# A change to a kernel

A Trainium2 kernel in Tile for eight cores. Each change is traced through the code before it is run; then its result is given, and at the end why.

## The inputs

From the reference program:

~~~python
kernel_name = 'mk_conv_seq_d2_conv_nchw64_9b43a4'
~~~

The reference program's inputs, by name, type and shape, before any split over the cores:

~~~text
x: bfloat16 [8, 64, 64, 64]
L0_conv_g_w: bfloat16 [32, 64]
L0_conv_g_b: bfloat16 [32]
L0_conv_theta_w: bfloat16 [32, 64]
L0_conv_theta_b: bfloat16 [32]
L0_conv_phi_w: bfloat16 [32, 64]
L0_conv_phi_b: bfloat16 [32]
L0_conv_W_w: bfloat16 [64, 32]
L0_conv_W_b: bfloat16 [64]
L0_conv_Wz1_w: bfloat16 [64, 32]
L0_conv_Wz1_b: bfloat16 [64]
L0_conv_mb: bfloat16 [32, 256]
L1_conv_weight: bfloat16 [64, 64]
~~~

## The kernel

This version passes the check below.

~~~python
import concourse.bass as bass
import concourse.tile as tile
from concourse import mybir
from concourse.masks import make_identity
BF = mybir.dt.bfloat16
F32 = mybir.dt.float32
AF = mybir.ActivationFunctionType
OP = mybir.AluOpType
C = 64
N = 4096
CI = 32
NT = 8
NJ = 32
G = 2
K2 = 85.0
DL = -95.0
def input_shard_spec():
    return {"x": (("core_a", "core_b", "hbm"), None, None, None)}
def kernel(tc, ins, outs):
    nc = tc.nc
    out = outs[0]
    groups = [list(range(8))]
    scale = float(CI) ** -0.5
    with (
        tc.sbuf_pool(name="const", bufs=1) as cp,
        tc.sbuf_pool(name="work", bufs=2) as wp,
        tc.sbuf_pool(name="epool", bufs=10) as ep,
        tc.psum_pool(name="ps", bufs=2) as ps,
        tc.psum_pool(name="pacc", bufs=1) as pacc,
        tc.psum_pool(name="pc", bufs=1) as pcp,
        tc.psum_pool(name="ptp", bufs=1) as ptp,
        tc.psum_pool(name="pm", bufs=1) as pm,
    ):
        xin = ins["x"].rearrange("b c h w -> (b c) (h w)")
        col = lambda n: ins[n].rearrange("(c o) -> c o", o=1)
        ttb = cp.tile([32, 65], BF, name="ttb")
        ppb = cp.tile([32, 65], BF, name="ppb")
        xq = cp.tile([128, N], BF, name="xq")
        nc.scalar.dma_start(out=ttb[:, 0:64], in_=ins["L0_conv_theta_w"][:, :])
        nc.sync.dma_start(out=ppb[:, 0:64], in_=ins["L0_conv_phi_w"][:, :])
        nc.scalar.dma_start(out=ttb[:, 64:65], in_=col("L0_conv_theta_b"))
        nc.sync.dma_start(out=xq[0:64, 0:512], in_=xin[:, 0:512])
        nc.scalar.dma_start(out=xq[0:64, 512:1024], in_=xin[:, 512:1024])
        nc.sync.dma_start(out=xq[0:64, 1024:2560], in_=xin[:, 1024:2560])
        mbc = cp.tile([32, 256], BF, name="mbc")
        nc.scalar.dma_start(out=ppb[:, 64:65], in_=col("L0_conv_phi_b"))
        nc.scalar.dma_start(out=mbc[:], in_=ins["L0_conv_mb"][:, :])
        nc.sync.dma_start(out=xq[0:64, 2560:4096], in_=xin[:, 2560:4096])
        wg = cp.tile([96, 64], BF, name="wg")
        gw = cp.tile([64, 32], BF, name="gw")
        vmb = cp.tile([128, 2, 33], BF, name="vmb")
        wwst = cp.tile([64, 64], BF, name="wwst")
        w1 = cp.tile([64, 64], BF, name="w1")
        bst = cp.tile([128, 8], BF, name="bst")
        nc.gpsimd.dma_start(out=wg[0:32, :], in_=ins["L0_conv_g_w"][:, :])
        nc.gpsimd.dma_start(out=wwst[:, 0:32], in_=ins["L0_conv_W_w"][:, :])
        nc.gpsimd.dma_start(out=wwst[:, 32:64], in_=ins["L0_conv_Wz1_w"][:, :])
        nc.sync.dma_start(out=w1[:], in_=ins["L1_conv_weight"][:, :])
        for r in range(2):
            nc.sync.dma_start(out=bst[r * 64:(r + 1) * 64, 2:3], in_=col("L0_conv_W_b"))
            nc.sync.dma_start(out=bst[r * 64:(r + 1) * 64, 3:4], in_=col("L0_conv_Wz1_b"))
        nc.sync.dma_start(out=bst[0:32, 4:5], in_=col("L0_conv_g_b"))
        warm = cp.tile([128, 1], F32, name="warm")
        nc.vector.memset(warm[:], 0.0)
        nc.scalar.activation(warm[:], warm[:], AF.Exp)
        nc.vector.memset(xq[64:128, 0:512], 1.0)
        nc.vector.memset(xq[64:128, 512:N], 1.0)
        lu = cp.tile([64, 128], BF, name="lu")
        kb = cp.tile([128, 256], BF, name="kb")
        U = cp.tile([128, N], BF, name="U")
        lb = cp.tile([32, 128], BF, name="lb")
        pw = pm.tile([128, 512], F32, name="pmt2", tag="pm")
        nc.tensor.matmul(pw[0:64, 0:65], ppb[:, 0:64], ttb[:], start=True, stop=True)
        nc.vector.tensor_copy(lu[:, 0:64], pw[0:64, 0:64])
        nc.vector.tensor_scalar(lu[:, 64:128], pw[0:64, 64:65].to_broadcast([64, 64]), 1.0 / 64, None, OP.mult)
        def u_step(t, p, eng):
            nc.tensor.matmul(p, lu[:], xq[0:64, t * 512:(t + 1) * 512], start=True, stop=True)
        def u_evac(t, p, eng):
            sl = slice(t * 512, (t + 1) * 512)
            if eng == "v":
                nc.vector.tensor_copy(U[:, sl], p)
            else:
                nc.scalar.copy(U[:, sl], p)
        ident = cp.tile([128, 128], BF, name="ident")
        make_identity(nc, ident[:])
        for k in range(0, 8, G):
            pt = ps.tile([128, G * 512], F32, name="st", tag="s")
            for b, t in enumerate(range(k, min(8, k + G))):
                u_step(t, pt[:, b * 512:(b + 1) * 512], None)
            for b, t in enumerate(range(k, min(8, k + G))):
                u_evac(t, pt[:, b * 512:(b + 1) * 512], "v" if t % 2 == 0 else "s")
        nc.vector.tensor_copy(lb[:, 0:64], ppb[:, 0:64])
        nc.vector.tensor_scalar(lb[:, 64:128], ppb[:, 64:65].to_broadcast([32, 64]), 1.0 / 64, None, OP.mult)
        pk = pm.tile([128, 512], F32, name="pmt2", tag="pm")
        nc.tensor.matmul(pk[:, 0:256], lb[:], mbc[:], start=True, stop=True)
        nc.vector.tensor_scalar(kb[:], pk[:, 0:256], scale, None, OP.mult)
        vg = cp.tile([128, NJ, 33], BF, name="vg")
        nc.gpsimd.memset(vg[:, :, 32:33], 1.0)
        nc.gpsimd.memset(vmb[:, :, 32:33], 1.0)
        mbT = pm.tile([128, 512], BF, name="pmt", tag="pm")
        nc.tensor.transpose(mbT[:, 0:32], mbc[:, 0:128], ident[0:32, 0:32])
        nc.tensor.transpose(mbT[:, 32:64], mbc[:, 128:256], ident[0:32, 0:32])
        nc.tensor.transpose(mbT[0:64, 64:128], wwst[:], ident[0:64, 0:64])
        nc.tensor.transpose(mbT[0:64, 128:160], wg[0:32, :], ident[0:32, 0:32])
        ww = cp.tile([64, 128], BF, name="ww")
        nc.vector.tensor_copy(gw[:], mbT[0:64, 128:160])
        nc.vector.tensor_copy(vmb[:, :, 0:32], mbT[:, 0:64].rearrange("p (k c) -> p k c", c=32))
        nc.vector.tensor_copy(ww[:, 0:64], mbT[0:64, 64:128])
        nc.vector.tensor_copy(ww[:, 64:128], mbT[0:64, 64:128])
        for h in range(2):
            pg = pm.tile([128, 512], F32, name="pmt2", tag="pm")
            for j in range(16):
                jj = h * 16 + j
                nc.tensor.matmul(pg[:, j * 32:(j + 1) * 32], xq[0:64, jj * 128:(jj + 1) * 128], gw[:], start=True, stop=True)
            nc.vector.tensor_copy(vg[:, h * 16:(h + 1) * 16, 0:32], pg[:].rearrange("p (j c) -> p j c", c=32))
        pb = pm.tile([128, 512], F32, name="pmt2", tag="pm")
        bf = cp.tile([128, 8], F32, name="bf")
        nc.tensor.matmul(pb[:, 0:1], ww[0:32, :], bst[0:32, 4:5], start=True, stop=True)
        nc.vector.tensor_add(bf[:, 2:3], bst[:, 2:3], bst[:, 3:4])
        nc.vector.tensor_add(bf[:, 3:4], bf[:, 2:3], pb[:, 0:1])
        zbias = bf[:, 3:4]
        ident2 = cp.tile([64, 128], BF, name="ident2")
        nc.gpsimd.tensor_copy(ident2[:, 0:64], ident[0:64, 0:64])
        nc.gpsimd.tensor_copy(ident2[:, 64:128], ident[0:64, 0:64])
        negone = cp.tile([64, 64], BF, name="negone")
        nc.gpsimd.memset(negone[:], -1.0 / 64)
        zd = cp.tile([128, N], BF, name="zd")
        zk = cp.tile([128, N], BF, name="zk")
        zq = cp.tile([128, N], BF, name="zq")
        nc.gpsimd.memset(zk[64:96, :], 1.0)
        nc.gpsimd.memset(zq[96:128, :], 1.0)
        sel = cp.tile([128, 1], BF, name="sel")
        nc.gpsimd.memset(sel[:], 0.0)
        nc.gpsimd.memset(sel[64:96, :], 1.0)
        wcol = cp.tile([128, NJ], F32, name="wcol")
        cacc = cp.tile([128, NT, 260], F32, name="cacc")
        vc = cp.tile([128, NJ, 65], BF, name="vc")
        nc.gpsimd.memset(vc[:, :, 64:65], 1.0)
        every = cp.tile([128, NT, 8, 256], BF, name="every")
        mine = cp.tile([128, NT, 256], BF, name="mine")
        bcol = cp.tile([128, 4], F32, name="bcol")
        nc.vector.memset(bcol[:, 0:1], K2)
        nc.vector.memset(bcol[:, 1:2], DL)
        nc.vector.memset(bcol[:, 2:3], 0.5 * (DL - K2))
        state = {}
        def scoresA(t, tiles):
            st = ps.tile([128, G * 512], F32, name="st", tag="s")
            qs = slice(t * 512, (t + 1) * 512)
            for b, (kind, j) in enumerate(tiles):
                o = st[:, b * 512:(b + 1) * 512]
                lhs = kb if kind == "b" else U
                nc.tensor.matmul(o, lhs[:, j * 128:(j + 1) * 128], xq[:, qs], start=True, stop=True)
            return st
        def scoresC(t, js, sym):
            st = ps.tile([128, G * 512], F32, name="st", tag="s")
            kk = 128 if sym else 96
            for b, j in enumerate(js):
                nc.tensor.matmul(st[:, b * 512:(b + 1) * 512], zk[0:kk, j * 128:(j + 1) * 128],
                                 zq[0:kk, t * 512:(t + 1) * 512], start=True, stop=True)
            return st
        def expo(st, n, bias=0.0):
            e = ep.tile([128, G * 512], BF, name="e", tag="e")
            nc.scalar.activation(e[:, 0:n * 512], st[:, 0:n * 512], AF.Exp, bias=bias)
            return e
        def pvA(t, e, tiles, last):
            first = t not in state
            if first:
                state[t] = pacc.tile([128, 512], F32, name="acc", tag="acc")
            acc = state[t]
            for b, (kind, j) in enumerate(tiles):
                for it in range(4):
                    off = it * 66 + (33 if kind == "b" else 0)
                    nc.tensor.matmul(acc[:, off:off + 33], e[:, b * 512 + it * 128: b * 512 + (it + 1) * 128],
                                     vmb[:, j, :] if kind == "b" else vg[:, j, :],
                                     start=first, stop=last and b == len(tiles) - 1, skip_group_check=True)
                    first = False
        def pvC(acc, e, js, first, last):
            for b, j in enumerate(js):
                for it in range(4):
                    nc.tensor.matmul(acc[:, it * 65:(it + 1) * 65], e[:, b * 512 + it * 128: b * 512 + (it + 1) * 128],
                                     vc[:, j, :], start=first, stop=last and b == len(js) - 1, skip_group_check=True)
                    first = False
        def epiA(t):
            acc = state[t]
            av = acc[:, 0:264].rearrange("p (i k c) -> p (i k) c", i=4, c=33)
            yy = wp.tile([128, 4, 64], BF, name="yy")
            YY = wp.tile([64, 512], BF, name="YY")
            zsq = wp.tile([64, 512], BF, name="zsq")
            qs = slice(t * 512, (t + 1) * 512)
            def s0():
                rl = wp.tile([128, 8, 1], F32, name="rl")
                nc.vector.reciprocal(rl[:], av[:, :, 32:33])
                nc.vector.tensor_tensor(yy[:].rearrange("p i (k c) -> p (i k) c", c=32), av[:, :, 0:32],
                                        rl[:].to_broadcast([128, 8, 32]), OP.mult)
            def s1():
                p = pm.tile([128, 512], BF, name="pmt", tag="pm")
                for it in range(4):
                    nc.tensor.transpose(p[0:64, it * 128:(it + 1) * 128], yy[:, it, :], ident[:])
                nc.vector.tensor_copy(YY[:], p[0:64, :])
            def s2():
                p = pm.tile([128, 512], F32, name="pmt2", tag="pm")
                nc.tensor.matmul(p[:], ww[:], YY[:], start=True, stop=False)
                nc.tensor.matmul(p[:], ident2[:], xq[0:64, qs], start=False, stop=True)
                nc.vector.tensor_scalar(zd[:, qs], p[:], zbias, None, OP.add)
                nc.gpsimd.tensor_copy(zk[0:64, qs], zd[0:64, qs])
                nc.gpsimd.tensor_copy(zq[0:64, qs], zd[0:64, qs])
                nc.vector.tensor_mul(zsq[:], zd[0:64, qs], zd[0:64, qs])
            def s3():
                p = pm.tile([128, 512], F32, name="pmt2", tag="pm")
                nc.tensor.matmul(p[64:128, :], negone[:], zsq[:], start=True, stop=True)
                nc.vector.tensor_copy(zq[64:96, qs], p[64:96, :])
                nc.vector.tensor_copy(zk[96:128, qs], p[96:128, :])
            def s4():
                p = pm.tile([128, 512], F32, name="pmt2", tag="pm")
                for it in range(4):
                    j = t * 4 + it
                    nc.tensor.matmul(p[:, it * 64:(it + 1) * 64], zd[0:64, j * 128:(j + 1) * 128], w1[:], start=True, stop=True)
                    nc.tensor.matmul(p[:, 256 + it:257 + it], zq[:, j * 128:(j + 1) * 128], sel[:], start=True, stop=True)
                nc.vector.tensor_copy(vc[:, t * 4:(t + 1) * 4, 0:64], p[:, 0:256].rearrange("p (j c) -> p j c", c=64))
                nc.scalar.activation(wcol[:, t * 4:(t + 1) * 4], p[:, 256:260], AF.Exp, bias=bcol[:, 2:3], scale=-0.5)
            return [s0, s1, s2, s3, s4]
        def epiC(t, acc, fresh):
            yo = wp.tile([128, 2, 2, 64], BF, name="yo")
            def s0():
                src = acc
                if not fresh:
                    src = wp.tile([128, 260], F32, name="csum")
                    nc.vector.tensor_tensor(src[:], acc[:, 0:260], cacc[:, t, :], OP.add)
                av = src[:, 0:260].rearrange("p (i c) -> p i c", c=65)
                rl = wp.tile([128, 4, 1], F32, name="rlc")
                nc.vector.reciprocal(rl[:], av[:, :, 64:65])
                for a in range(2):
                    nc.vector.tensor_tensor(yo[:, :, a, :], av[:, 2 * a:2 * a + 2, 0:64],
                                            rl[:, 2 * a:2 * a + 2].to_broadcast([128, 2, 64]), OP.mult)
            def s1():
                p = pm.tile([128, 512], BF, name="pmt", tag="pm")
                for h in range(2):
                    nc.tensor.transpose(p[:, h * 128:(h + 1) * 128], yo[:, h].rearrange("p a c -> p (a c)"), ident[:])
                for a in range(2):
                    pr = slice(a * 64, (a + 1) * 64)
                    nc.vector.tensor_tensor(mine[pr, t, :], p[pr, 0:256], zd[pr, t * 512 + a * 256: t * 512 + (a + 1) * 256], OP.add)
            def s2():
                with tc.collective(replica_groups=groups, shared_outs=[every[:, t]], sems=1) as cc:
                    (recv,) = cc.sems
                    inc = cc.remote_dma_broadcast_einops(every[:, t], mine[:, t], remote_sem=recv, repeat="R p f -> S p R f")
                    cc.wait_inc(recv, inc, acquire=[every[:, t]])
                ov = out.rearrange("r c h w -> c r (h w)")
                for a in range(2):
                    (nc.sync if a == 0 else nc.gpsimd).dma_start(
                        out=ov[:, :, t * 512 + a * 256: t * 512 + (a + 1) * 256], in_=every[a * 64:(a + 1) * 64, t])
            return [s0, s1, s2]
        LAG = 2
        agenda = {}
        def at(n, f):
            agenda.setdefault(n, []).append(f)
        def emit_A(n, t, g):
            tl = [("b", 0), ("b", 1)] + [("a", j) for j in range(NJ)]
            tiles = tl[g * G:(g + 1) * G]
            last = g == 16
            e = expo(scoresA(t, tiles), len(tiles))
            at(n + LAG, lambda: pvA(t, e, tiles, last))
            if last:
                for k, f in enumerate(epiA(t)):
                    at(n + LAG + k, f)
        csess = {}
        pairs = {}
        def emit_C(n, kind, t, u, half, first, last):
            js = [u * 4 + half * 2, u * 4 + half * 2 + 1]
            sym = kind == "sym"
            e = expo(scoresC(t, js, sym), 2, bias=bcol[:, 0:1] if sym else bcol[:, 1:2])
            d = e
            if sym:
                d = ep.tile([128, G * 512], BF, name="es", tag="es", bufs=4)
                for b, j in enumerate(js):
                    nc.vector.tensor_scalar(d[:, b * 512:(b + 1) * 512], e[:, b * 512:(b + 1) * 512],
                                            wcol[:, j:j + 1], wcol[:, j:j + 1], OP.mult, OP.mult)
            key = (kind == "rev", t, u if kind == "rev" else None)
            def direct():
                if first:
                    csess[key] = pcp.tile([128, 512], F32, name="accC", tag="accC")
                pvC(csess[key], d, js, first, last)
                if last:
                    if kind != "rev" and t < NT - 1:
                        nc.vector.tensor_copy(cacc[:, t, :], csess[key][:, 0:260])
            at(n + LAG + (1 if sym else 0), direct)
            if last and (kind == "rev" or t == NT - 1):
                def fin():
                    for k, f in enumerate(epiC(t, csess[key], kind != "rev")):
                        at(cur[0] + k, f) if k else f()
                at(n + LAG, fin)
            if sym:
                pairs.setdefault((t, u), []).append(e)
                if half == 1:
                    es = pairs[(t, u)]
                    et = ep.tile([128, 4, 512], BF, name="et", tag="et", bufs=3)
                    def trans(h):
                        pt = ptp.tile([128, 2, 512], BF, name="pT", tag="pT")
                        for i in range(2):
                            it = h * 2 + i
                            for jj in range(4):
                                nc.tensor.transpose(pt[:, i, jj * 128:(jj + 1) * 128],
                                                    es[jj // 2][:, (jj % 2) * 512 + it * 128:(jj % 2) * 512 + (it + 1) * 128], ident[:])
                        for i in range(2):
                            w = wcol[:, t * 4 + h * 2 + i: t * 4 + h * 2 + i + 1]
                            nc.vector.tensor_scalar(et[:, h * 2 + i, :], pt[:, i, :], w, w, OP.mult, OP.mult)
                    def pvt():
                        p = pm.tile([128, 512], F32, name="pmt2", tag="pm")
                        first = True
                        for it in range(4):
                            for jj in range(4):
                                nc.tensor.matmul(p[:, jj * 65:(jj + 1) * 65], et[:, it, jj * 128:(jj + 1) * 128],
                                                 vc[:, t * 4 + it, :], start=first, stop=it == 3, skip_group_check=True)
                                first = False
                        nc.vector.tensor_tensor(cacc[:, u, :], p[:, 0:260], cacc[:, u, :], OP.add)
                    at(n + LAG, lambda: trans(0))
                    at(n + LAG + 1, lambda: trans(1))
                    at(n + LAG + 3, pvt)
        def c_groups(t):
            res = []
            sess = [("non", t, t)] + [("sym" if t < NT - 1 else "non", t, u) for u in range(t)]
            for k, (kind, tt, u) in enumerate(sess):
                for half in range(2):
                    res.append((kind, tt, u, half, k == 0 and half == 0, k == len(sess) - 1 and half == 1))
            if t == NT - 1:
                for u in range(t):
                    for half in range(2):
                        res.append(("rev", u, t, half, half == 0, half == 1))
            return res
        slots = []
        for t in range(NT):
            for g in range(17):
                slots.append((t * 17 + g, 0, ("A", t, g)))
            cg = c_groups(t)
            for k, c in enumerate(cg):
                slots.append(((t + 1) * 17 + 6 + k * 17.0 / len(cg) if t < NT - 1 else (t + 1) * 17 + 6 + k * 0.01, 1 + k, ("C",) + c))
        slots.sort(key=lambda q: (q[0], q[1]))
        cur = [0]
        n = 0
        while n < len(slots) or agenda:
            cur[0] = n
            if n < len(slots):
                item = slots[n][2]
                if item[0] == "A":
                    emit_A(n, item[1], item[2])
                else:
                    kind, t, u, half, first, last = item[1:]
                    if kind == "rev":
                        emit_C(n, kind, t, u, half, first, last)
                    else:
                        emit_C(n, kind, t, u, half, first, last)
            fs = agenda.get(n, [])
            k = 0
            while k < len(fs):
                fs[k]()
                k += 1
            agenda.pop(n, None)
            n += 1
~~~

## The check

Each version is built for the chip and then run in the instruction-level simulator with its race detector on. The run must end, and the outputs must be finite and agree with the reference within bounds. A version can fail by a data race, a semaphore race, a deadlock, NaN or inf, wrong values, a read of memory that it has not written, or a refusal by the build. The simulator fills memory that was never written with NaN and refuses most reads of bytes that still belong to an earlier tile. Tile gives a tile its slot at its first write; tiles of one tag take their slots in the order in which the code first writes them, while other ready work may be reordered; a deadlock over slots is found when the kernel is built. The race detector takes semaphore waits and drains, with what follows from them, as order. Queue order serves between TensorE's matmuls and transposes, except in the row-tile case below; on another engine it does not order a compute instruction's write after an earlier compute instruction's read, whatever the distance. It also counts as data races, when nothing orders them, two engines on one PSUM bank and 32-partition quadrant, reads included; two matmuls from different row tiles of one tiling mode into one bank and quadrant; and two Pool instructions in which different Q7 cores both read or both write the same 16 partitions, the cores being counted from each operand's start partition. A wait on an engine's compute instruction covers its earlier compute instructions. Most reads of SBUF or PSUM bytes last written under another tensor's name are refused, padding included.

## Change 1, to the kernel above

~~~diff
--- before.py
+++ after.py
@@ -24,12 +24,11 @@
     with (
         tc.sbuf_pool(name="const", bufs=1) as cp,
         tc.sbuf_pool(name="work", bufs=2) as wp,
-        tc.sbuf_pool(name="epool", bufs=10) as ep,
+        tc.sbuf_pool(name="epool", bufs=28) as ep,
         tc.psum_pool(name="ps", bufs=2) as ps,
         tc.psum_pool(name="pacc", bufs=1) as pacc,
         tc.psum_pool(name="pc", bufs=1) as pcp,
-        tc.psum_pool(name="ptp", bufs=1) as ptp,
-        tc.psum_pool(name="pm", bufs=1) as pm,
+        tc.psum_pool(name="pm", bufs=2) as pm,
     ):
         xin = ins["x"].rearrange("b c h w -> (b c) (h w)")
         col = lambda n: ins[n].rearrange("(c o) -> c o", o=1)
@@ -240,81 +239,102 @@
                     pr = slice(a * 64, (a + 1) * 64)
                     nc.vector.tensor_tensor(mine[pr, t, :], p[pr, 0:256], zd[pr, t * 512 + a * 256: t * 512 + (a + 1) * 256], OP.add)
             def s2():
-                with tc.collective(replica_groups=groups, shared_outs=[every[:, t]], sems=1) as cc:
-                    (recv,) = cc.sems
-                    inc = cc.remote_dma_broadcast_einops(every[:, t], mine[:, t], remote_sem=recv, repeat="R p f -> S p R f")
-                    cc.wait_inc(recv, inc, acquire=[every[:, t]])
+                recv = cc.sems[t]
+                inc = cc.remote_dma_broadcast_einops(every[:, t], mine[:, t], remote_sem=recv, repeat="R p f -> S p R f")
+                cc.wait_inc(recv, inc, acquire=[every[:, t]])
                 ov = out.rearrange("r c h w -> c r (h w)")
                 for a in range(2):
-                    (nc.sync if a == 0 else nc.gpsimd).dma_start(
+                    nc.sync.dma_start(
                         out=ov[:, :, t * 512 + a * 256: t * 512 + (a + 1) * 256], in_=every[a * 64:(a + 1) * 64, t])
             return [s0, s1, s2]
         LAG = 2
-        agenda = {}
-        def at(n, f):
-            agenda.setdefault(n, []).append(f)
+        BUDGET = 900
+        mustrun = {}
+        chains = []
+        cnt = [0]
+        def chain(ready, units, prio):
+            cnt[0] += 1
+            chains.append([prio, cnt[0], ready, list(units)])
+            chains.sort(key=lambda q: (q[0], q[1]))
         def emit_A(n, t, g):
             tl = [("b", 0), ("b", 1)] + [("a", j) for j in range(NJ)]
             tiles = tl[g * G:(g + 1) * G]
             last = g == 16
             e = expo(scoresA(t, tiles), len(tiles))
-            at(n + LAG, lambda: pvA(t, e, tiles, last))
-            if last:
-                for k, f in enumerate(epiA(t)):
-                    at(n + LAG + k, f)
+            def run():
+                pvA(t, e, tiles, last)
+                if last:
+                    f = epiA(t)
+                    f[0]()
+                    chain(cur[0] + 1, [(264, f[1], 1), (526, f[2], 1), (263, f[3], 1), (200, f[4], 1)], 0)
+            mustrun.setdefault(n + LAG, []).append((140, run))
+            return 526
         csess = {}
+        sess_left = {}
+        sess_closed = set()
+        open_sess = []
         pairs = {}
         def emit_C(n, kind, t, u, half, first, last):
             js = [u * 4 + half * 2, u * 4 + half * 2 + 1]
             sym = kind == "sym"
-            e = expo(scoresC(t, js, sym), 2, bias=bcol[:, 0:1] if sym else bcol[:, 1:2])
+            e = expo(scoresC(t, js, sym), 2, bias=K2 if sym else DL)
             d = e
             if sym:
-                d = ep.tile([128, G * 512], BF, name="es", tag="es", bufs=4)
+                d = ep.tile([128, G * 512], BF, name="es", tag="es", bufs=14)
                 for b, j in enumerate(js):
                     nc.vector.tensor_scalar(d[:, b * 512:(b + 1) * 512], e[:, b * 512:(b + 1) * 512],
                                             wcol[:, j:j + 1], wcol[:, j:j + 1], OP.mult, OP.mult)
-            key = (kind == "rev", t, u if kind == "rev" else None)
+            key = (kind == "rev", t)
+            sess_left[key] = sess_left.get(key, 0) + 1
+            if last:
+                sess_closed.add(key)
             def direct():
-                if first:
+                fst = key not in csess
+                if fst:
                     csess[key] = pcp.tile([128, 512], F32, name="accC", tag="accC")
-                pvC(csess[key], d, js, first, last)
-                if last:
+                    open_sess.append(key)
+                sess_left[key] -= 1
+                done = sess_left[key] == 0 and key in sess_closed
+                pvC(csess[key], d, js, fst, done)
+                if done:
+                    open_sess.remove(key)
                     if kind != "rev" and t < NT - 1:
                         nc.vector.tensor_copy(cacc[:, t, :], csess[key][:, 0:260])
-            at(n + LAG + (1 if sym else 0), direct)
-            if last and (kind == "rev" or t == NT - 1):
-                def fin():
-                    for k, f in enumerate(epiC(t, csess[key], kind != "rev")):
-                        at(cur[0] + k, f) if k else f()
-                at(n + LAG, fin)
-            if sym:
-                pairs.setdefault((t, u), []).append(e)
-                if half == 1:
-                    es = pairs[(t, u)]
-                    et = ep.tile([128, 4, 512], BF, name="et", tag="et", bufs=3)
-                    def trans(h):
-                        pt = ptp.tile([128, 2, 512], BF, name="pT", tag="pT")
-                        for i in range(2):
-                            it = h * 2 + i
-                            for jj in range(4):
-                                nc.tensor.transpose(pt[:, i, jj * 128:(jj + 1) * 128],
-                                                    es[jj // 2][:, (jj % 2) * 512 + it * 128:(jj % 2) * 512 + (it + 1) * 128], ident[:])
-                        for i in range(2):
-                            w = wcol[:, t * 4 + h * 2 + i: t * 4 + h * 2 + i + 1]
-                            nc.vector.tensor_scalar(et[:, h * 2 + i, :], pt[:, i, :], w, w, OP.mult, OP.mult)
-                    def pvt():
-                        p = pm.tile([128, 512], F32, name="pmt2", tag="pm")
-                        first = True
-                        for it in range(4):
-                            for jj in range(4):
-                                nc.tensor.matmul(p[:, jj * 65:(jj + 1) * 65], et[:, it, jj * 128:(jj + 1) * 128],
-                                                 vc[:, t * 4 + it, :], start=first, stop=it == 3, skip_group_check=True)
-                                first = False
-                        nc.vector.tensor_tensor(cacc[:, u, :], p[:, 0:260], cacc[:, u, :], OP.add)
-                    at(n + LAG, lambda: trans(0))
-                    at(n + LAG + 1, lambda: trans(1))
-                    at(n + LAG + 3, pvt)
+                    else:
+                        f = epiC(t, csess[key], kind != "rev")
+                        f[0]()
+                        chain(cur[0] + 1, [(140, f[1], 1), (0, f[2], 1)], 0)
+            direct.key = key
+            if not sym:
+                chain(n + LAG, [(264, direct, 0)], 1)
+                return 526
+            pairs.setdefault((t, u), []).append((e, direct))
+            if half == 1:
+                es = [q[0] for q in pairs[(t, u)]]
+                d0, d1 = [q[1] for q in pairs[(t, u)]]
+                et = ep.tile([128, 4, 512], BF, name="et", tag="et", bufs=3)
+                def trans(h):
+                    pt = pm.tile([128, 2, 512], BF, name="pT", tag="pm")
+                    for i in range(2):
+                        it = h * 2 + i
+                        for jj in range(4):
+                            nc.tensor.transpose(pt[:, i, jj * 128:(jj + 1) * 128],
+                                                es[jj // 2][:, (jj % 2) * 512 + it * 128:(jj % 2) * 512 + (it + 1) * 128], ident[:])
+                    for i in range(2):
+                        w = wcol[:, t * 4 + h * 2 + i: t * 4 + h * 2 + i + 1]
+                        nc.vector.tensor_scalar(et[:, h * 2 + i, :], pt[:, i, :], w, w, OP.mult, OP.mult)
+                def pvt():
+                    p = pm.tile([128, 512], F32, name="pmt2", tag="pm")
+                    first = True
+                    for it in range(4):
+                        for jj in range(4):
+                            nc.tensor.matmul(p[:, jj * 65:(jj + 1) * 65], et[:, it, jj * 128:(jj + 1) * 128],
+                                             vc[:, t * 4 + it, :], start=first, stop=it == 3, skip_group_check=True)
+                            first = False
+                    nc.vector.tensor_tensor(cacc[:, u, :], p[:, 0:260], cacc[:, u, :], OP.add)
+                    assert (False, u) in csess and (False, u) not in open_sess
+                chain(n + LAG, [(528, lambda: trans(0), 0), (264, d0, 0), (528, lambda: trans(1), 0), (264, d1, 1), (528, pvt, 1)], 1)
+            return 526
         def c_groups(t):
             res = []
             sess = [("non", t, t)] + [("sym" if t < NT - 1 else "non", t, u) for u in range(t)]
@@ -332,26 +352,42 @@
                 slots.append((t * 17 + g, 0, ("A", t, g)))
             cg = c_groups(t)
             for k, c in enumerate(cg):
-                slots.append(((t + 1) * 17 + 6 + k * 17.0 / len(cg) if t < NT - 1 else (t + 1) * 17 + 6 + k * 0.01, 1 + k, ("C",) + c))
+                slots.append(((t + 1) * 17 + 7 + k * 17.0 / len(cg) if t < NT - 1 else (t + 1) * 17 + 7 + k * 0.01, 1 + k, ("C",) + c))
         slots.sort(key=lambda q: (q[0], q[1]))
         cur = [0]
         n = 0
-        while n < len(slots) or agenda:
-            cur[0] = n
-            if n < len(slots):
-                item = slots[n][2]
-                if item[0] == "A":
-                    emit_A(n, item[1], item[2])
-                else:
-                    kind, t, u, half, first, last = item[1:]
-                    if kind == "rev":
-                        emit_C(n, kind, t, u, half, first, last)
-                    else:
-                        emit_C(n, kind, t, u, half, first, last)
-            fs = agenda.get(n, [])
-            k = 0
-            while k < len(fs):
-                fs[k]()
-                k += 1
-            agenda.pop(n, None)
-            n += 1
+        with (
+            tc.collective(replica_groups=groups, shared_outs=[every[:]], sems=8) as cc,
+            tc.manual_schedule(engines={mybir.EngineType.PE, mybir.EngineType.Activation, mybir.EngineType.DVE}),
+        ):
+            while n < len(slots) or chains or mustrun:
+                cur[0] = n
+                used = 0
+                if n < len(slots):
+                    item = slots[n][2]
+                    used += emit_A(n, item[1], item[2]) if item[0] == "A" else emit_C(n, *item[1:])
+                for cost, f in mustrun.pop(n, []):
+                    f()
+                    used += cost
+                progress = True
+                while progress:
+                    progress = False
+                    backlog = sum(u[0] for c in chains for u in c[3])
+                    for c in list(chains):
+                        if c[2] > n:
+                            continue
+                        cost, f, gap = c[3][0]
+                        fkey = getattr(f, "key", None)
+                        if fkey is not None and open_sess and open_sess[0] != fkey:
+                            continue
+                        if c[0] > 0 and used + cost > BUDGET + backlog / 12:
+                            continue
+                        c[3].pop(0)
+                        if not c[3]:
+                            chains.remove(c)
+                        f()
+                        used += cost
+                        c[2] = n + gap
+                        progress = True
+                        break
+                n += 1
~~~

### Trace

1. Hunks in order.
 - Pools: `ep` goes from 10 to 28 buffers; `ptp` is removed; `pm` goes from 1 to 2 buffers.
 - `epiC.s2`: one shared collective with `cc.sems[t]`; both output DMAs go on `nc.sync`.
 - The agenda becomes `mustrun` plus priority `chains` with a budget; `epiA` and `epiC` units become chains.
 - `emit_C`: the bias becomes `K2`/`DL` as floats; `es` gets 14 buffers; the key is `(kind == "rev", t)`; `sess_left`, `sess_closed` and `open_sess` gate `accC`; `pT` moves to tag "pm"; `pvt` asserts.
 - C slots start at +7 instead of +6.
 - The main loop runs inside one `tc.collective` and `tc.manual_schedule` for PE, Activation and DVE.

2. PSUM. `ps` holds 2 x 4 KiB = 4 banks, `pacc` 1, `pc` 1, `pm` 2. `pT` is [128,2,512] bf16 = 2 KiB, one bank. The total is 8 of 8, so it fits.

3. SBUF in bytes per partition.
 - Const: `xq`, `U`, `zd`, `zk`, `zq` 40960; `every` 32768; `mine` 4096; `cacc` 8320; `vc` 4160; `vg` 2112; the small tiles about 3470. Sum about 95886.
 - Work: 4160 x 2 = 8320.
 - Epool: 28 x 2048 + 14 x 2048 + 3 x 4096 = 98304.
 - The total is about 202510. The Trainium skill's SBUF page gives about 208 KiB usable (212992), so some 10 KB remain.

4. Float bias: `bias=K2 if sym else DL`. Is it a legal operand? The skill's ScalarE page says scale and bias may be immediates or [128,1] pointers. The values equal those in `bcol`, so the result is the same. How the builder lowers a nonzero float is not printed, and it remains a small risk.

5. With program order on PE, ACT and DVE, a slot deadlock needs a first write whose slot is released only by a later line. `pm`: every unit (`s1`..`s4`, `trans`, `pvt`, `epiC.s1`) writes and reads its tile within the unit, so two slots suffice. `acc`: `f[0]()` runs right after the last `pvA`, so `s0` reads it before the next t writes it.

6. `accC`, one slot. Can two sessions be live at once? `if fkey is not None and open_sess and open_sess[0] != fkey: continue` blocks a foreign `direct`. On `done`, either the copy to `cacc` or `epiC`'s `f[0]()` reads the bank in the same call, before the next session can open. `done` needs `sess_left == 0` and the key in `sess_closed`; the last direct is emitted with `last`, so it fires exactly once. `fst = key not in csess` gives one start per session. Rev keys are `(True, u)`, distinct from `(False, t)`.

7. `et`, three slots: `trans(0)` has no key, so can many chains take an `et` and stall at `d0`? Chains are sorted by age. An older head costs at most 528, so if a younger `trans(0)` fits, a ready older head fits and runs first. Older heads are unready only in the LAG or in the one-tick gap after `d1`. At that gap, chain 1 waits at `pvt` and chain 2 may hold its `et`; a third would need chain 2 to spend 1584 in the same tick. A session's chains are all older than the next session's, so key blocking does not pile them up. About two are live.

8. `es` and `e` lifetimes under backlog. Session 6 adds 2 x 264 + 6 x 2112 = 13200 over 31 ticks, about 426 a tick. An A tick starts at 526 + 140 = 666; a 528 unit fits once backlog/12 ≥ 294, that is, backlog 3528. The backlog therefore settles near a few thousand, about two or three pairs, against 14 `es` slots (seven pairs) and 28 `e` slots. Session 7 issues 30 `e` tiles, one a tick.

9. Does a score read precede its writer? For t=7: the last A slot is n=185. Session 6's slots k=8..13 fill 186..191, and session 7 starts at n=192. The mustrun at 187 runs `f[0]`; the chain gives `s1` 188, `s2` 189, `s3` 190, `s4` 191, with priority 0 skipping the budget. `zk`, `zq`, `vc` and `wcol` are therefore written before 192. For a smaller t, eight A slots lie between, so the first C is at n0+9 or later while `s4` is at n0+6.

10. `cacc` ordering. `pvt` adds into `cacc[:, u, :]`; the assert proves only that session u closed earlier. Could a rev `epiC` read `cacc[:, 5, :]` while session 6's last `pvt` is starved, since a 264 direct may fit where 528 does not? At a C tick used is 526, so 528 needs backlog ≥ 1848 (526 + 528 = 1054 = 900 + 154). The last sym chain is emitted at 191 and ready at 193. With no residue: `trans(0)` at 193 (backlog 2640), `d0` at 194, `trans(1)` at 195 (2376), `d1` at 196, leaving 528 + 5 x 264 = 1848. One session-7 direct then fits exactly, leaving 1584; at 197 emission restores 1848, and `pvt` passes because the test is a strict `>`. A later close only means more queued directs and a larger backlog. `pvt` therefore runs about 20 ticks before rev u=5, whose second half is ready only at 221. The margin is zero at the threshold, but the order holds.

11. The assert in `pvt`: `(False, u) in csess and not in open_sess`. Session u closed before session t opened, and `pvt` follows `d1` of session t, so it holds.

12. `yo`, `csum` and `rlc`, two slots. `yo` lives from `f[0]` to `f[1]` in the next tick, where priority 0 runs first. Three closings in one tick need five directs, 1320 against 900 + backlog/12; the tail backlog is about 1500, so at most three directs run. Two slots suffice.

13. Collective. Each t uses its own `cc.sems[t]`, incremented once by its broadcast and waited once with `acquire=[every[:, t]]`. Eight semaphores serve eight t, so no wait can be met by another t's increment. Slices of `every` are disjoint; `mine[:, t]` is written in `s1` one tick before `s2`. Every core runs the same order 7, 0..6. Both output DMAs read `every` after the acquire. How `tc.collective` spans other work is not printed.

14. Loop end: past the last slot, used starts at 0 and every unit costs ≤ 528 < 900, so chains empty. `chains.remove(c)` compares distinct `cnt`. Closures bind per call, and `d0`, `d1` and `es` come from `pairs` in order. The matmul flags of `pvt` and `pvC` keep one start per bank; `pT` never shares a live bank with an accumulation.

15. Weighing. No fault is certain. The riskiest new access is the read of `cacc[:, t, :]` by rev `epiC` against the late `pvt`; the strict test `used + cost > BUDGET + backlog / 12` together with age sorting closes it. Residual doubt sits on the float bias in the builder and on the kernel-wide collective with manual order. The forecast is that the version passes.

Verdict before the run: it passes the check (chance of passing: 73 in 100).

### Result

The version passed the check.

## Why change 1 passed

A near version deadlocked:

~~~text
concourse.bass_interp.DeadlockException: Deadlock detected!
Tile accC_1228 (needed by I-1229, InstMatmult from kernel.py::179) is waiting for a slot of tag 'accC' (without tag= or offset=, a tile's tag is its name) of pool 'pc' (bufs=1); all of that tag's slots are held by accC_928.
If the tiles on a line above must be live at the same time, raise bufs= for their tag or give some of them another tag.
Core 0, ins I-1230, InstMatmult from kernel.py::179 deadlocked waiting for instruction I-1229, InstMatmult from kernel.py::179 to start in instruction I-1230
[cut]
~~~

From that version to this one (the hunks that bear on the fault; 2 others are left out):

~~~diff
--- before.py
+++ after.py
@@ -271,4 +271,7 @@
             return 526
         csess = {}
+        sess_left = {}
+        sess_closed = set()
+        open_sess = []
         pairs = {}
         def emit_C(n, kind, t, u, half, first, last):
@@ -278,14 +281,22 @@
             d = e
             if sym:
-                d = ep.tile([128, G * 512], BF, name="es", tag="es", bufs=8)
+                d = ep.tile([128, G * 512], BF, name="es", tag="es", bufs=14)
                 for b, j in enumerate(js):
                     nc.vector.tensor_scalar(d[:, b * 512:(b + 1) * 512], e[:, b * 512:(b + 1) * 512],
                                             wcol[:, j:j + 1], wcol[:, j:j + 1], OP.mult, OP.mult)
             key = (kind == "rev", t)
+            sess_left[key] = sess_left.get(key, 0) + 1
+            if last:
+                sess_closed.add(key)
             def direct():
-                if first:
+                fst = key not in csess
+                if fst:
                     csess[key] = pcp.tile([128, 512], F32, name="accC", tag="accC")
-                pvC(csess[key], d, js, first, last)
-                if last:
+                    open_sess.append(key)
+                sess_left[key] -= 1
+                done = sess_left[key] == 0 and key in sess_closed
+                pvC(csess[key], d, js, fst, done)
+                if done:
+                    open_sess.remove(key)
                     if kind != "rev" and t < NT - 1:
                         nc.vector.tensor_copy(cacc[:, t, :], csess[key][:, 0:260])
@@ -294,6 +305,7 @@
                         f[0]()
                         chain(cur[0] + 1, [(140, f[1], 1), (0, f[2], 1)], 0)
+            direct.key = key
             if not sym:
-                mustrun.setdefault(n + LAG, []).append((264, direct))
+                chain(n + LAG, [(264, direct, 0)], 1)
                 return 526
             pairs.setdefault((t, u), []).append((e, direct))
@@ -365,4 +378,7 @@
                             continue
                         cost, f, gap = c[3][0]
+                        fkey = getattr(f, "key", None)
+                        if fkey is not None and open_sess and open_sess[0] != fkey:
+                            continue
                         if c[0] > 0 and used + cost > BUDGET + backlog / 12:
                             continue
~~~

The place most easily broken is `accC`: pool `pc` has `bufs=1`, and `tc.manual_schedule` fixes the order of PE, Activation and DVE as emitted. If a second session opens its tile while matmuls of the first are still queued in `chains`, the new tile's first matmul stands ahead of the ones that must finish before the slot is freed.

The near version allowed this. Its non-sym `direct` went to `mustrun` at `n + LAG`, while sym ones waited in budgeted chains. Its message shows it: `accC_1228`, needed by I-1229, waits for the slot held by `accC_928`, and I-1230 waits behind I-1229. The message does not name the sessions; likely the earlier one still had sym matmuls in its chains.

Here every `direct` is chained and carries `direct.key`. `open_sess[0] != fkey` with `continue` holds a foreign session back. `sess_left[key] == 0 and key in sess_closed` closes a session only after its last queued matmul, and the `cacc` copy or `epiC`'s `f[0]()`, which reads the bank, is emitted in that same call. The deciding rule, one slot per live `accC` tile under a fixed order, comes from the code and the message.

On a chip. No chip run of this version is shown, and a pass in the simulator leaves that open.

The trace in hindsight. Step 6 decided it: it quotes the `open_sess` gate and the single `done`, the exact lines absent from the near version. Step 15 ranks the `cacc` read as riskiest; the near run shows the `accC` slot breaking instead.

Step 13 is false in "incremented once by its broadcast": each of eight senders adds 2 to every receiver's semaphore, 16 in all (32 for a Shared destination). `cc.wait_inc` only declares the count, and the output DMAs reading `every[:, t]` wait for it.

Step 8 is false in "over 31 ticks, about 426 a tick": only nine A slots interleave with session 6's 14, which run from n=169 to 191, so 13200 falls on 23 ticks, about 574 a tick. Its backlog estimate rests on that rate; the pass shows only that the slots sufficed.

Recounted and right: 202510 bytes in step 3, slots 186 to 191 in step 9, the 1054 tie in step 10.

Steps 4 and 13 left the float bias lowering and the collective's span open; the pass settles both for the build and simulator only.

To carry over. When work on a one-slot accumulator moves into budgeted queues under a fixed engine order, check that no later session can write its tile before the earlier session's last matmul and read are emitted, whichever queue each uses.
